# A change to a kernel

A Trainium2 kernel in Tile. Each change is traced through the code before it is run; then its result is given, and at the end why.

## The inputs

From the reference program:

~~~python
kernel_name = 'mk_vit_tower_d1_tok_img256_e98e00'
~~~

The reference program's inputs, by name, type and shape:

~~~text
x: float32 [4, 64, 512, 64]
L0_tok_W: float32 [256, 1152]
L0_attn_Wq: float32 [256, 256]
L0_attn_bq: float32 [256]
L0_attn_Wk: float32 [256, 256]
L0_attn_bk: float32 [256]
L0_attn_Wv: float32 [256, 256]
L0_attn_bv: float32 [256]
L0_attn_decay: float32 [256]
L0_attn_ln1_g: float32 [256]
L0_attn_ln1_b: float32 [256]
L0_attn_W1: float32 [1024, 256]
L0_attn_b1: float32 [1024]
L0_attn_W2: float32 [256, 1024]
L0_attn_b2: float32 [256]
L0_attn_ln2_g: float32 [256]
L0_attn_ln2_b: float32 [256]
L0_ffn_router_w: float32 [8, 256]
L0_ffn_w1: float32 [8, 256, 256]
L0_ffn_b1: float32 [8, 256]
L0_ffn_w2: float32 [8, 256, 256]
L0_ffn_b2: float32 [8, 256]
~~~

## The kernel

This version passes the check below.

~~~python
from contextlib import ExitStack
import numpy as np
import concourse.bass as bass
import concourse.tile as tile
from concourse import mybir
from concourse.bass import ds, ts
from concourse.masks import make_identity
from concourse._compat import with_exitstack
F32 = mybir.dt.float32
BF16 = mybir.dt.bfloat16
I32 = mybir.dt.int32
U32 = mybir.dt.uint32
AF = mybir.ActivationFunctionType
ALU = mybir.AluOpType
AX = mybir.AxisListType
SP = mybir.EngineType.SP
PSUM = bass.MemoryType.PSUM
P = 128
PATCH, STRIDE = 16, 8
NF = PATCH // 2 + 1
EPS = 1e-5
TERMS = list(range(NF)) + [NF + f for f in range(1, NF - 1)]
NT = len(TERMS)
J = STRIDE // 2
BQ, BK, BV, DEC, G1, B1, G2, B2, MB1 = 0, 2, 4, 6, 8, 10, 12, 14, 16
TT = 4
BLK = TT * P
GR = 256
NEXP = 8
ROW = 260
C_COEF = 0
C_TID = C_COEF + J * NT
C_IOTA = C_TID + TT
C_BASE = C_IOTA + NEXP
C_PADT = C_BASE + NEXP
C_N = C_PADT + 2
def sizes(tokens):
    cap = -(-tokens // GR) * GR + GR
    slots = 2 * tokens // GR + NEXP - 1
    return cap, slots
@with_exitstack
def vit_tower_kernel(
    ctx: ExitStack,
    tc: tile.TileContext,
    x: bass.AP,
    cst: bass.AP,
    wtok: bass.AP,
    wqkv: bass.AP,
    vecs: bass.AP,
    w1: bass.AP,
    w2: bass.AP,
    mb2: bass.AP,
    rw: bass.AP,
    ew: bass.AP,
    out: bass.AP,
    PER: int,
    VB: int,
):
    nc = tc.nc
    D = wtok.shape[1]
    C = wtok.shape[0] // (2 * NF)
    H = w1.shape[1]
    E = NEXP
    KD, KH = D // P, H // P
    XC = x.shape[1]
    NBLK = x.shape[0] // P
    TOK = NBLK * BLK
    N2 = BLK // VB // 2
    CAP, SLOTS = sizes(TOK)
    EW = ew.shape[1]
    LASTB = E * CAP // GR
    const = ctx.enter_context(tc.tile_pool(name="const", bufs=1))
    xpool = ctx.enter_context(tc.tile_pool(name="xp", bufs=3))
    dram = ctx.enter_context(tc.tile_pool(name="dram", bufs=1, space=bass.MemoryType.DRAM))
    xreg = dram.tile([E * CAP + GR, ROW], F32, name="xreg")
    def load_x(k):
        xt = xpool.tile([P, XC], F32, name="xt")
        nc.sync.dma_start(out=xt, in_=x[ts(k, P), :])
        return xt
    cs_sb = const.tile([P, cst.shape[1]], F32)
    nc.scalar.dma_start(out=cs_sb, in_=cst)
    wA = const.tile([P, J, D], F32)
    wB = const.tile([P, J, D], F32)
    wM = const.tile([P, J, D], F32)
    with tc.tile_pool(name="prep", bufs=1) as prep:
        wf = prep.tile([P, NT, D], F32)
        wv = wtok.rearrange("(r c) d -> c r d", c=C)
        for h in range(2):
            rows = slice(h * C, (h + 1) * C)
            nc.scalar.dma_start(out=wf[rows, 0:NF, :], in_=wv[:, 0:NF, :])
            nc.scalar.dma_start(out=wf[rows, NF:NT, :], in_=wv[:, NF + 1 : 2 * NF - 1, :])
        odd = prep.tile([P, J, D], F32)
        for j in range(J):
            for par, dst in ((0, wM), (1, odd)):
                for r in range(par, NT, 2):
                    c = C_COEF + j * NT + r
                    if r == par:
                        nc.vector.tensor_scalar(dst[:, j, :], wf[:, r, :], cs_sb[:, c : c + 1], None, ALU.mult)
                    else:
                        nc.vector.scalar_tensor_tensor(
                            dst[:, j, :], wf[:, r, :], cs_sb[:, c : c + 1], dst[:, j, :], ALU.mult, ALU.add
                        )
            nc.vector.scalar_tensor_tensor(wA[:, j, :], wM[:, j, :], 0.5, odd[:, j, :], ALU.mult, ALU.add)
            nc.vector.scalar_tensor_tensor(wB[:, j, :], wM[:, j, :], -0.5, odd[:, j, :], ALU.mult, ALU.add)
    vec = const.tile([P, vecs.shape[1]], F32)
    nc.scalar.dma_start(out=vec, in_=vecs)
    wqkv_sb = const.tile([P, 3, KD, D], F32)
    nc.scalar.dma_start(out=wqkv_sb, in_=wqkv.rearrange("w (k p) d -> p w k d", p=P))
    w1_sb = const.tile([P, KD, H], F32)
    nc.scalar.dma_start(out=w1_sb, in_=w1.rearrange("(k p) h -> p k h", p=P))
    w2_sb = const.tile([P, KH, D], F32)
    nc.scalar.dma_start(out=w2_sb, in_=w2.rearrange("(k p) d -> p k d", p=P))
    rw_sb = const.tile([P, KD, 32], F32)
    nc.gpsimd.memset(rw_sb, 0.0)
    nc.scalar.dma_start(out=rw_sb[:, :, 0:E], in_=rw.rearrange("(k p) e -> p k e", p=P))
    mb2_sb = const.tile([P, D], F32)
    nc.scalar.dma_start(out=mb2_sb, in_=mb2.partition_broadcast(P))
    ident = const.tile([P, P], F32)
    make_identity(nc, ident)
    before = const.tile([P, P], BF16)
    nc.gpsimd.memset(before, 1.0)
    nc.gpsimd.affine_select(
        before, before, pattern=[[1, P]], compare_op=ALU.is_gt, fill=0.0, base=0, channel_multiplier=-1
    )
    every = const.tile([P, P], BF16)
    nc.gpsimd.memset(every, 1.0)
    iota_e = cs_sb[:, C_IOTA : C_IOTA + E]
    starts = cs_sb[:, C_BASE + 1 : C_BASE + E]
    nidx = cs_sb[:, C_N : C_N + SLOTS]
    pad = const.tile([P, 2, ROW], F32)
    nc.gpsimd.memset(pad, 0.0)
    nc.gpsimd.tensor_copy(pad[:, :, D], cs_sb[:, C_PADT : C_PADT + 2])
    nc.gpsimd.memset(pad[:, :, D + 1 : D + 2], -1.0)
    pad_dma = nc.sync.dma_start(out=xreg[E * CAP : E * CAP + GR, :].rearrange("(p i) c -> p i c", i=2), in_=pad)
    tc.add_to_no_dep_group("scatter", pad_dma.ins)
    nc.sync.dma_start(out=out[TOK : TOK + GR, :].rearrange("(p i) d -> p i d", i=2), in_=pad[:, :, 0:D])
    tab = const.tile([P, SLOTS], F32)
    nc.vector.memset(tab, 0.0)
    cur = const.tile([P, E], F32, name="cur0")
    nc.vector.tensor_scalar(cur, cs_sb[:, C_BASE : C_BASE + E], float(GR), None, ALU.mult)
    filled = cs_sb[:, C_BASE : C_BASE + E]
    total = const.tile([P, 1], F32, name="total0")
    nc.vector.memset(total, 0.0)
    ones_e = const.tile([P, E], F32)
    nc.vector.memset(ones_e, 1.0)
    one = ctx.enter_context(tc.tile_pool(name="one", bufs=1))
    two = ctx.enter_context(tc.tile_pool(name="two", bufs=2))
    three = ctx.enter_context(tc.tile_pool(name="three", bufs=3))
    small = ctx.enter_context(tc.tile_pool(name="small", bufs=2))
    p_mm = ctx.enter_context(tc.tile_pool(name="p_mm", bufs=4, space=PSUM))
    p_tm = ctx.enter_context(tc.tile_pool(name="p_tm", bufs=3, space=PSUM))
    p_sm = ctx.enter_context(tc.tile_pool(name="p_sm", bufs=1, space=PSUM))
    def rsqrt(v, name):
        n = v.shape[1]
        half = small.tile([P, n], I32, name=f"{name}_i")
        nc.vector.tensor_scalar(half, v.bitcast(I32), 1, None, ALU.logical_shift_right)
        yi = small.tile([P, n], I32, name=f"{name}_y")
        nc.vector.tensor_scalar(yi, half, -1.0, float(0x5F3759DF), ALU.mult, ALU.add)
        y = yi.bitcast(F32)
        a = small.tile([P, n], F32, name=f"{name}_a")
        for _ in range(3):
            nc.vector.tensor_tensor(a, y, y, ALU.mult)
            nc.vector.scalar_tensor_tensor(a, a, -0.5, v, ALU.mult, ALU.mult)
            nc.vector.scalar_tensor_tensor(y, a, 1.5, y, ALU.add, ALU.mult)
        return y
    def stats(src):
        st = small.tile([P, TT, 6], F32, name="st")
        mv = small.tile([P, TT, 2], F32, name="mv")
        for t in range(TT):
            nc.vector.bn_stats(st[:, t, :], src[:, t, :])
            nc.vector.bn_aggr(mv[:, t, :], st[:, t, :])
        ve = small.tile([P, TT], F32, name="ve")
        nc.vector.tensor_scalar(ve, mv[:, :, 1], EPS, None, ALU.add)
        return mv, rsqrt(ve, "rs")
    def normalize(dst, src, mv, r):
        for t in range(TT):
            nc.vector.tensor_scalar(
                dst[:, t, 0:D], src[:, t, :], mv[:, t, 0:1], r[:, t : t + 1], ALU.subtract, ALU.mult
            )
    def to_features(src, natural, g=None, b=None):
        dst = three.tile([P, KD, BLK], F32, name="hT")
        for k in range(KD):
            ps = p_mm.tile([P, BLK], F32, name="mm")
            for t in range(TT):
                nc.tensor.transpose(ps[:, ts(t, P)], src[:, t, ts(k, P)], ident)
            o, i = dst[:, k, :], ps
            if not natural:
                o = o.rearrange("f (g p a) -> f g a p", g=2, a=2)
                i = ps.rearrange("f (g a p) -> f g a p", g=2, a=2)
            if g is None:
                nc.scalar.copy(o, i)
            else:
                nc.scalar.activation(
                    o, i, AF.Identity, bias=vec[:, b + k : b + k + 1], scale=vec[:, g + k : g + k + 1]
                )
        return dst
    def feature_mm(w, rhs, m):
        ps = p_mm.tile([P, BLK], F32, name="mm")
        for k in range(KD):
            nc.tensor.matmul(ps, lhsT=w[:, k, ts(m, P)], rhs=rhs[:, k, :], start=k == 0, stop=k == KD - 1)
        return ps
    class Block:
        def __init__(self, k):
            self.k = k
        def pairs(self):
            xt = load_x(self.k)
            ev = xt[:, 0 : J * VB * (N2 + 1)].rearrange("q (a n) -> q a n", n=N2 + 1)
            self.odd = xt[:, J * VB * (N2 + 1) :].rearrange("q (j a) -> q j a", j=J)
            od = self.odd.rearrange("q j (v n) -> q (j v) n", n=N2)
            self.dif = two.tile([P, 2, J, VB * N2], F32, name="dif")
            d = self.dif.rearrange("q w j (v n) -> q w (j v) n", n=N2)
            nc.gpsimd.tensor_tensor(d[:, 0], ev[:, :, 0:N2], od, ALU.subtract)
            nc.gpsimd.tensor_tensor(d[:, 1], od, ev[:, :, 1:], ALU.subtract)
        def tokens(self):
            def product(ps, d, g, wt):
                for j in range(J):
                    nc.tensor.matmul(ps, lhsT=d[:, j, ts(g, P)], rhs=wt[:, j, :], start=j == 0, stop=j == J - 1)
            self.h = h = three.tile([P, TT, D], F32, name="h")
            ps = p_tm.tile([P, 2, D], F32, name="tm")
            for g in range(2):
                product(ps[:, g, :], self.odd, g, wM)
            both = two.tile([P, 2, D], F32, name="both")
            nc.scalar.copy(both, ps)
            for g in range(2):
                ps = p_tm.tile([P, 2, D], F32, name="tm")
                product(ps[:, 0, :], self.dif[:, 0], g, wA)
                product(ps[:, 1, :], self.dif[:, 1], g, wB)
                nc.vector.tensor_tensor(
                    h[:, 2 * g : 2 * g + 2, :], ps, both[:, g : g + 1, :].to_broadcast([P, 2, D]), ALU.add
                )
        def norm1(self):
            mv, r1 = stats(self.h)
            v2 = small.tile([P, TT], F32, name="v2")
            nc.vector.tensor_tensor(v2, r1, r1, ALU.mult)
            nc.vector.tensor_tensor(v2, v2, mv[:, :, 1], ALU.mult)
            nc.vector.tensor_scalar(v2, v2, EPS, None, ALU.add)
            r2 = rsqrt(v2, "rt")
            nc.vector.tensor_tensor(r2, r2, r1, ALU.mult)
            self.r1 = small.tile([P, TT], F32, name="r1")
            nc.vector.tensor_copy(self.r1, r1)
            self.shift = small.tile([P, TT], F32, name="shift")
            nc.vector.scalar_tensor_tensor(self.shift, mv[:, :, 0], -1.0, r1, ALU.mult, ALU.mult)
            self.z = two.tile([P, TT, D], F32, name="z")
            normalize(self.z, self.h, mv, r2)
        def features1(self):
            self.hT = to_features(self.z, False, G1, B1)
        def qkv(self, carry):
            hT = self.hT
            ks = one.tile([P, KD, BLK], F32, name="ks")
            self.ret = mem = two.tile([P, KD, BLK], F32, name="mem")
            for m in range(KD):
                at = slice(m, m + 1)
                pk = feature_mm(wqkv_sb[:, 1], hT, m)
                nc.scalar.activation(ks[:, m, :], pk, AF.Identity, bias=vec[:, BK + m : BK + m + 1])
                pv = feature_mm(wqkv_sb[:, 2], hT, m)
                nc.vector.scalar_tensor_tensor(
                    ks[:, m, :], pv, vec[:, BV + m : BV + m + 1], ks[:, m, :], ALU.add, ALU.mult
                )
                nc.vector.tensor_tensor_scan(
                    mem[:, m, :],
                    vec[:, DEC + m : DEC + m + 1].to_broadcast([P, BLK]),
                    ks[:, m, :],
                    0.0 if self.k % PER == 0 else carry[:, at],
                    ALU.mult,
                    ALU.add,
                )
                nc.vector.tensor_copy(carry[:, at], mem[:, m, BLK - 1 : BLK])
                pq = feature_mm(wqkv_sb[:, 0], hT, m)
                nc.vector.scalar_tensor_tensor(
                    mem[:, m, :], pq, vec[:, BQ + m : BQ + m + 1], mem[:, m, :], ALU.add, ALU.mult
                )
        def norm2(self):
            h, x1 = self.h, two.tile([P, TT, D], F32, name="z")
            for g in range(2):
                ps = p_tm.tile([P, 2, D], F32, name="tm")
                for a in range(2):
                    for k in range(KD):
                        cols = self.ret[:, k, g * 2 * P + a : (g + 1) * 2 * P : 2]
                        nc.tensor.transpose(ps[:, a, ts(k, P)], cols, ident)
                for a in range(2):
                    t = 2 * g + a
                    nc.vector.scalar_tensor_tensor(
                        x1[:, t, :], h[:, t, :], self.r1[:, t : t + 1], ps[:, a, :], ALU.mult, ALU.add
                    )
            mv, r = stats(x1)
            for t in range(TT):
                nc.vector.scalar_tensor_tensor(
                    h[:, t, :], x1[:, t, :], self.shift[:, t : t + 1], h[:, t, :], ALU.add, ALU.add
                )
            normalize(x1, x1, mv, r)
            nc.gpsimd.tensor_tensor(h, h, mb2_sb.unsqueeze(1).to_broadcast([P, TT, D]), ALU.add)
            self.z = x1
        def features2(self):
            self.hT = to_features(self.z, True, G2, B2)
        def mlp1(self):
            self.aT = aT = one.tile([P, KH, BLK], F32, name="aT")
            for m in range(KH):
                ps = feature_mm(w1_sb, self.hT, m)
                nc.scalar.activation(aT[:, m, :], ps, AF.Relu, bias=vec[:, MB1 + m : MB1 + m + 1])
        def mlp2(self):
            h, aT = self.h, self.aT
            for t2 in range(TT // 2):
                ps = p_tm.tile([P, 2, D], F32, name="tm")
                for i in range(2):
                    for k in range(KH):
                        nc.tensor.matmul(
                            ps[:, i, :],
                            lhsT=aT[:, k, ts(t2 * 2 + i, P)],
                            rhs=w2_sb[:, k, :],
                            start=k == 0,
                            stop=k == KH - 1,
                        )
                nc.vector.tensor_tensor(h[:, ts(t2, 2), :], ps, h[:, ts(t2, 2), :], ALU.add)
        def norm3(self):
            h = self.h
            self.row = row = two.tile([P, TT, ROW], F32, name="row")
            mv, r = stats(h)
            normalize(row, h, mv, r)
            nc.gpsimd.tensor_tensor(h, h, row[:, :, 0:D], ALU.add)
            dma = nc.sync.dma_start(
                out=out[ts(self.k, BLK), :].rearrange("(g p a) d -> p g (a d)", g=2, a=2),
                in_=h.rearrange("p (g a) d -> p g (a d)", a=2),
            )
            tc.declare_no_dep(dma.ins, group="add", reason="no row of these tokens has been dispatched yet")
        def logits(self):
            tokT = to_features(self.row, True)
            lps = p_sm.tile([P, P], F32, name="sm")
            for k in range(KD):
                for t in range(TT):
                    nc.tensor.matmul(
                        lps[32 * t : 32 * t + 32, :],
                        lhsT=rw_sb[:, k, :],
                        rhs=tokT[:, k, ts(t, P)],
                        start=k == 0,
                        stop=k == KD - 1,
                    )
            lf = one.tile([P, P], F32, name="lf")
            nc.scalar.copy(lf, lps)
            lt = p_sm.tile([P, TT, 32], F32, name="sm")
            nc.tensor.transpose(lt.rearrange("p t e -> p (t e)"), lf, ident)
            self.lg = one.tile([P, TT, E], F32, name="lg")
            nc.vector.tensor_copy(self.lg, lt[:, :, 0:E])
        def route(self):
            nonlocal cur
            lg, row = self.lg, self.row
            mx = one.tile([P, TT, 8], F32, name="mx")
            ix = one.tile([P, TT, 8], U32, name="ix")
            for t in range(TT):
                nc.vector.max(mx[:, t, :], lg[:, t, :])
                nc.vector.max_index(ix[:, t, :], mx[:, t, :], lg[:, t, :])
            ef = one.tile([P, TT, 2], F32, name="ef")
            nc.vector.tensor_copy(ef, ix[:, :, 0:2])
            ex = one.tile([P, TT], F32, name="ex")
            nc.vector.tensor_tensor(ex, mx[:, :, 1], mx[:, :, 0], ALU.subtract)
            nc.scalar.activation(ex, ex, AF.Tanh, scale=0.5)
            wide = [P, TT, 2, E]
            oh = one.tile(wide, BF16, name="oh")
            nc.vector.tensor_tensor(
                oh,
                ef.unsqueeze(3).to_broadcast(wide),
                iota_e.unsqueeze(1).unsqueeze(1).to_broadcast(wide),
                ALU.is_equal,
            )
            ohs = one.tile([P, TT + 1, E], BF16, name="ohs")
            nc.vector.memset(ohs[:, TT, :], 0.0)
            nc.vector.tensor_tensor(ohs[:, 0:TT, :], oh[:, :, 0, :], oh[:, :, 1, :], ALU.add)
            ps = p_sm.tile([P, TT + 1, E], F32, name="sm")
            nc.tensor.matmul(ps, lhsT=before, rhs=ohs, start=True, stop=False)
            for t in range(TT):
                nc.tensor.matmul(
                    ps[:, t + 1 :, :],
                    lhsT=every,
                    rhs=ohs[:, t : t + 1, :].to_broadcast([P, TT - t, E]),
                    start=False,
                    stop=t == TT - 1,
                )
            rows = small.tile([P, TT + 1, E], F32, name="rows")
            nc.vector.tensor_tensor(rows, ps, cur.unsqueeze(1).to_broadcast([P, TT + 1, E]), ALU.add)
            cur = rows[:, TT, :]
            pick = one.tile(wide, F32, name="pick")
            nc.vector.tensor_tensor(pick, oh, rows[:, 0:TT, :].unsqueeze(2).to_broadcast(wide), ALU.mult)
            pf = one.tile([P, TT, 2], F32, name="pf")
            nc.vector.tensor_reduce(pf, pick, AX.X, ALU.add)
            pos = small.tile([P, TT, 2], I32, name="pos")
            nc.vector.tensor_copy(pos, pf)
            nc.vector.tensor_scalar(row[:, :, D + 2], ex, 0.5, 0.5, ALU.mult, ALU.add)
            nc.vector.tensor_scalar(row[:, :, D + 3], ex, -1.0, None, ALU.mult)
            nc.vector.tensor_copy(row[:, :, D + 1], ef[:, :, 0])
            nc.vector.tensor_scalar(row[:, :, D], cs_sb[:, C_TID : C_TID + TT], float(self.k * BLK), None, ALU.add)
            for t in range(TT):
                for i in range(2):
                    dma = nc.gpsimd.indirect_dma_start(
                        out=xreg,
                        out_offset=bass.IndirectOffsetOnAxis(ap=pos[:, t, i : i + 1], axis=0),
                        in_=row[:, t, :],
                        in_offset=None,
                    )
                    tc.declare_no_dep(dma.ins, group="scatter", reason="no row is written twice")
                    tc.declare_no_dep(dma.ins, group="load", reason="a row is read only after it is written")
                    tc.add_to_no_dep_group("scatter", dma.ins)
    def account(lo, hi, past=0.0):
        nonlocal filled, total
        q = small.tile([P, E], F32, name="q")
        nc.vector.tensor_scalar(q, cur, past, 1.0 / GR, ALU.add, ALU.mult)
        nc.vector.tensor_scalar(q, q, -255.0 / 512.0, None, ALU.add)
        nc.vector.tensor_scalar(q, q, 2.0**23, 2.0**23, ALU.add, ALU.subtract)
        new = one.tile([P, E], F32, name="new")
        nc.vector.tensor_tensor(new, q, filled, ALU.subtract)
        upto = one.tile([P, E], F32, name="upto")
        nc.vector.tensor_tensor_scan(upto, ones_e, new, total, ALU.mult, ALU.add)
        first = one.tile([P, E], F32, name="first")
        nc.vector.tensor_tensor(first, upto, new, ALU.subtract)
        w = hi - lo
        wide = [P, w, E]
        def over(a):
            return a.unsqueeze(1).to_broadcast(wide)
        rel = one.tile([P, w, E], F32, name="rel")
        is_in = one.tile([P, w, E], F32, name="is_in")
        nc.vector.tensor_tensor(rel, nidx[:, lo:hi].unsqueeze(2).to_broadcast(wide), over(first), ALU.subtract)
        nc.vector.tensor_tensor(is_in, rel, over(new), ALU.is_lt)
        nc.vector.scalar_tensor_tensor(is_in, rel, 0.0, is_in, ALU.is_ge, ALU.mult)
        nc.vector.tensor_tensor(rel, rel, over(filled), ALU.add)
        nc.vector.scalar_tensor_tensor(rel, rel, -float(LASTB), is_in, ALU.add, ALU.mult)
        found = one.tile([P, w], F32, name="found")
        nc.vector.tensor_reduce(found, rel, AX.X, ALU.add)
        nc.vector.tensor_tensor(tab[:, lo:hi], tab[:, lo:hi], found, ALU.add)
        filled, total = q, upto[:, E - 1 : E]
        keep = small.tile([P, 1], F32, name="keep")
        nc.vector.tensor_copy(keep, total)
        total = keep
    def entries(lo, hi):
        n = hi - lo
        code = one.tile([P, n], F32, name="code")
        nc.vector.tensor_scalar(code, tab[:, lo:hi], float(LASTB), None, ALU.add)
        wide = [P, n, E - 1]
        ge = one.tile(wide, F32, name="ge7")
        nc.vector.tensor_tensor(
            ge, code.unsqueeze(2).to_broadcast(wide), starts.unsqueeze(1).to_broadcast(wide), ALU.is_ge
        )
        ex = small.tile([P, n], F32, name="gexp")
        nc.vector.tensor_reduce(ex, ge, AX.X, ALU.add)
        at = small.tile([P, 2, n], I32, name="at")
        nc.vector.tensor_scalar(at[:, 0, :], code, float(GR), None, ALU.mult)
        nc.vector.tensor_scalar(at[:, 1, :], ex, float(P), None, ALU.mult)
        return [(at, ex, i) for i in range(n)]
    def load_group(entry):
        at, ex, i = entry
        first = nc.values_load(
            at[0:1, 0, i : i + 1],
            engines=[SP],
            min_val=0,
            max_val=E * CAP,
            skip_runtime_bounds_check_because="a row block's number is at most that of the padding's",
        )
        wrow = nc.values_load(
            at[0:1, 1, i : i + 1],
            engines=[SP],
            min_val=0,
            max_val=(E - 1) * P,
            skip_runtime_bounds_check_because="it counts at most E - 1 starts",
        )
        xg = three.tile([P, 2, ROW], F32, name="xg")
        dma = nc.sync.dma_start(out=xg, in_=xreg[ds(first, GR), :].rearrange("(p i) c -> p i c", i=2))
        tc.add_to_no_dep_group("load", dma.ins)
        wg = three.tile([P, EW], F32, name="wg")
        nc.sync.dma_start(out=wg, in_=ew[ds(wrow, P), :])
        return xg, wg, ex[:, i : i + 1]
    def expert(xg, wg, ex):
        gate = small.tile([P, 2], F32, name="gate")
        nc.vector.scalar_tensor_tensor(gate, xg[:, :, D + 1], ex, xg[:, :, D + 3], ALU.is_equal, ALU.mult)
        nc.vector.tensor_tensor(gate, gate, xg[:, :, D + 2], ALU.add)
        tid = small.tile([P, 2], I32, name="tid")
        nc.vector.tensor_copy(tid, xg[:, :, D])
        ps = p_mm.tile([P, KD, GR], F32, name="mm")
        for k in range(KD):
            for i in range(2):
                nc.tensor.transpose(ps[:, k, ts(i, P)], xg[:, i, ts(k, P)], ident)
        xT = two.tile([P, KD, GR], F32, name="xT")
        nc.scalar.copy(xT, ps)
        ps = p_mm.tile([P, KD, GR], F32, name="mm")
        ge = two.tile([P, KD, GR], F32, name="ge")
        for m in range(KD):
            for k in range(KD):
                nc.tensor.matmul(
                    ps[:, m, :], lhsT=wg[:, k * D + m * P : k * D + (m + 1) * P], rhs=xT[:, k, :],
                    start=k == 0, stop=k == KD - 1,
                )
            c = 5 * D + m
            nc.scalar.activation(ge[:, m, :], ps[:, m, :], AF.Gelu, bias=wg[:, c : c + 1])
        ps = p_tm.tile([P, 2, D], F32, name="tm")
        for i in range(2):
            for k in range(KD):
                nc.tensor.matmul(
                    ps[:, i, :], lhsT=ge[:, k, ts(i, P)], rhs=wg[:, (2 + k) * D : (3 + k) * D],
                    start=k == 0, stop=k == KD - 1,
                )
        y = three.tile([P, 2, D], F32, name="y")
        nc.vector.tensor_tensor(y, ps, wg[:, 4 * D : 5 * D].unsqueeze(1).to_broadcast([P, 2, D]), ALU.add)
        first = None
        for i in range(2):
            nc.vector.tensor_scalar(y[:, i, :], y[:, i, :], gate[:, i : i + 1], None, ALU.mult)
            dma = nc.gpsimd.indirect_dma_start(
                out=out,
                out_offset=bass.IndirectOffsetOnAxis(ap=tid[:, i : i + 1], axis=0),
                in_=y[:, i, :],
                in_offset=None,
                compute_op=ALU.add,
            )
            if first is not None:
                tc.declare_no_dep(dma.ins, first, reason="an expert has no token twice")
            first = dma.ins
            tc.add_to_no_dep_group("add", dma.ins)
    ready = []
    loaded = []
    def group():
        if loaded:
            args = loaded.pop(0)
            if ready:
                loaded.append(load_group(ready.pop(0)))
            expert(*args)
    def load_some():
        while ready and len(loaded) < 2:
            loaded.append(load_group(ready.pop(0)))
    listed = 0
    front = back = None
    ahead = Block(0)
    ahead.pairs()
    carry = None
    for k in range(NBLK + 1):
        front, back = (ahead if k < NBLK else None), front
        load_some()
        if front:
            if k % PER == 0:
                carry = one.tile([P, KD], F32, name="carry")
            front.tokens()
            front.norm1()
        if back:
            back.mlp1()
        if k + 1 < NBLK:
            ahead = Block(k + 1)
            ahead.pairs()
        if front:
            front.features1()
        group()
        if front:
            front.qkv(carry)
        if back:
            back.mlp2()
            back.norm3()
        if front:
            front.norm2()
        group()
        if back:
            back.logits()
            back.route()
        group()
        if front:
            front.features2()
        if back:
            done = back.k + 1
            account(max(0, 4 * done - 11), min(4 * done, SLOTS))
            upto = max(0, 4 * done - 7)
            if upto > listed:
                ready += entries(listed, upto)
                listed = upto
        group()
    while loaded or ready:
        load_some()
        group()
    ends = one.tile([P, E], I32, name="ends")
    nc.vector.tensor_copy(ends, cur)
    for e in range(E):
        end = nc.values_load(
            ends[0:1, e : e + 1],
            engines=[SP],
            min_val=0,
            max_val=E * CAP - GR,
            skip_runtime_bounds_check_because="an expert has each token once, and a region one row block more",
        )
        dma = nc.sync.dma_start(out=xreg[ds(end, GR), :].rearrange("(p i) c -> p i c", i=2), in_=pad)
        tc.declare_no_dep(dma.ins, group="scatter", reason="no row is written twice")
        tc.declare_no_dep(dma.ins, group="load", reason="a row is read only after it is written")
        tc.add_to_no_dep_group("scatter", dma.ins)
    account(4 * NBLK - 7, SLOTS, GR - 1.0)
    ready += entries(listed, SLOTS)
    load_some()
    while loaded:
        group()
        load_some()
def _constants(tokens):
    cap, slots = sizes(tokens)
    t = np.arange(PATCH)[:, None]
    f = np.arange(NF)[None, :]
    a = 2 * np.pi * ((t * f) % PATCH) / PATCH
    full = np.concatenate([np.cos(a), -np.sin(a)], axis=1) / np.sqrt(PATCH)
    full = full[:STRIDE, TERMS].copy()
    full[:, 0::2] *= 2
    coef = np.repeat(full.reshape(2, J * NT), P // 2, axis=0)
    p = np.arange(P)[:, None]
    i = np.arange(TT)[None, :]
    tid = i // 2 * 2 * P + 2 * p + i % 2
    ones = np.ones((P, 1))
    e = np.arange(NEXP)[None, :]
    padt = tokens + 2 * p + np.arange(2)[None, :]
    parts = [coef, tid, ones * e, ones * e * (cap // GR), padt, ones * np.arange(slots)[None, :]]
    return np.concatenate(parts, axis=1).astype(np.float32)
def kernel(**inputs):
    import concourse.bacc as bacc
    from concourse.bass_utils import run_bass_kernel_spmd
    a = {k.removeprefix("L0_"): np.asarray(v) for k, v in inputs.items()}
    def columns(v):
        return v.reshape(-1, P).T
    def by_partition(w):
        e, d, f = w.shape
        return w.reshape(e, d // P, P, f).transpose(0, 2, 1, 3).reshape(e, P, d // P * f)
    vecs = [
        columns(a[f"attn_{n}"])
        for n in ("bq", "bk", "bv", "decay", "ln1_g", "ln1_b", "ln2_g", "ln2_b", "b1")
    ]
    B, C, T, V = a["x"].shape
    VB = BLK // (T // STRIDE)
    xs = a["x"].reshape(B, C, T // STRIDE, 2, J, V // VB, VB).transpose(0, 5, 3, 1, 4, 6, 2)
    edge = a["x"][:, :, T - 1].reshape(B, C, V // VB, VB).transpose(0, 2, 1, 3)
    edge = np.broadcast_to(edge[:, :, None, :, None, :, None], (*xs.shape[:-1], 1))
    rows = B * V // VB * P
    even = np.concatenate([xs[..., 0::2], edge], axis=-1).reshape(rows, -1)
    xs = np.concatenate([even, xs[..., 1::2].reshape(rows, -1)], axis=1)
    D = a["tok_W"].shape[0]
    TOK = B * V * (T // STRIDE)
    E = a["ffn_w1"].shape[0]
    ew = np.concatenate(
        [
            by_partition(a["ffn_w1"]),
            by_partition(a["ffn_w2"]),
            np.broadcast_to(a["ffn_b2"][:, None, :], (E, P, D)),
            a["ffn_b1"].reshape(E, D // P, P).transpose(0, 2, 1),
        ],
        axis=2,
    )
    given = {
        "x": xs,
        "cst": _constants(TOK),
        "wtok": a["tok_W"].T,
        "wqkv": np.stack([a["attn_Wq"].T, a["attn_Wk"].T, a["attn_Wv"].T]),
        "vecs": np.concatenate(vecs, axis=1),
        "w1": a["attn_W1"].T,
        "w2": a["attn_W2"].T,
        "mb2": a["attn_b2"],
        "rw": a["ffn_router_w"].T,
        "ew": ew.reshape(E * P, -1),
    }
    nc = bacc.Bacc("TRN2", target_bir_lowering=False, num_devices=1)
    arrays, args = {}, []
    for name, v in given.items():
        arrays[f"in_{name}"] = np.ascontiguousarray(v)
        args.append(nc.dram_tensor(f"in_{name}", v.shape, F32, kind="ExternalInput").ap())
    args.append(nc.dram_tensor("out_0", (TOK + GR, D), F32, kind="ExternalOutput").ap())
    with tile.TileContext(nc) as tc:
        vit_tower_kernel(tc, *args, V // VB, VB)
    r = run_bass_kernel_spmd(nc, [arrays], core_ids=[0])
    return r.results[0]["out_0"][:TOK].reshape(B, TOK // B, D)
~~~

## The check

Each version is built for the chip and then run in the instruction-level simulator with its race detector on. The run must end, and the outputs must be finite and agree with the reference within bounds. A version can fail by a data race, a semaphore race, a deadlock, NaN or inf, wrong values, a read of memory that it has not written, or a refusal by the build. The simulator fills memory that was never written with NaN and refuses most reads of bytes that still belong to an earlier tile. Tile gives a tile its slot at its first write; tiles of one tag take their slots in the order in which the code first writes them, while other ready work may be reordered; a deadlock over slots is found when the kernel is built.

## Change 1, to the kernel above

~~~diff
--- before.py
+++ after.py
@@ -146,6 +146,7 @@
     one = ctx.enter_context(tc.tile_pool(name="one", bufs=1))
     two = ctx.enter_context(tc.tile_pool(name="two", bufs=2))
     three = ctx.enter_context(tc.tile_pool(name="three", bufs=3))
+    four = ctx.enter_context(tc.tile_pool(name="four", bufs=4))
     small = ctx.enter_context(tc.tile_pool(name="small", bufs=2))
     p_mm = ctx.enter_context(tc.tile_pool(name="p_mm", bufs=4, space=PSUM))
     p_tm = ctx.enter_context(tc.tile_pool(name="p_tm", bufs=3, space=PSUM))
@@ -163,15 +164,18 @@
             nc.vector.scalar_tensor_tensor(a, a, -0.5, v, ALU.mult, ALU.mult)
             nc.vector.scalar_tensor_tensor(y, a, 1.5, y, ALU.add, ALU.mult)
         return y
-    def stats(src):
+    def stats(src, twice=False):
         st = small.tile([P, TT, 6], F32, name="st")
         mv = small.tile([P, TT, 2], F32, name="mv")
         for t in range(TT):
             nc.vector.bn_stats(st[:, t, :], src[:, t, :])
             nc.vector.bn_aggr(mv[:, t, :], st[:, t, :])
-        ve = small.tile([P, TT], F32, name="ve")
-        nc.vector.tensor_scalar(ve, mv[:, :, 1], EPS, None, ALU.add)
-        return mv, rsqrt(ve, "rs")
+        n = 2 if twice else 1
+        ve = small.tile([P, n * TT], F32, name=f"ve{n}")
+        nc.vector.tensor_scalar(ve[:, 0:TT], mv[:, :, 1], EPS, None, ALU.add)
+        if twice:
+            nc.vector.tensor_scalar(ve[:, TT:], mv[:, :, 1], 1.0 + EPS, EPS * EPS, ALU.mult, ALU.add)
+        return mv, rsqrt(ve, f"rs{n}")
     def normalize(dst, src, mv, r):
         for t in range(TT):
             nc.vector.tensor_scalar(
@@ -229,19 +233,12 @@
                     h[:, 2 * g : 2 * g + 2, :], ps, both[:, g : g + 1, :].to_broadcast([P, 2, D]), ALU.add
                 )
         def norm1(self):
-            mv, r1 = stats(self.h)
-            v2 = small.tile([P, TT], F32, name="v2")
-            nc.vector.tensor_tensor(v2, r1, r1, ALU.mult)
-            nc.vector.tensor_tensor(v2, v2, mv[:, :, 1], ALU.mult)
-            nc.vector.tensor_scalar(v2, v2, EPS, None, ALU.add)
-            r2 = rsqrt(v2, "rt")
-            nc.vector.tensor_tensor(r2, r2, r1, ALU.mult)
-            self.r1 = small.tile([P, TT], F32, name="r1")
-            nc.vector.tensor_copy(self.r1, r1)
+            mv, r = stats(self.h, True)
+            self.r1 = r[:, 0:TT]
+            self.z = two.tile([P, TT, D], F32, name="z")
+            normalize(self.z, self.h, mv, r[:, TT:])
             self.shift = small.tile([P, TT], F32, name="shift")
-            nc.vector.scalar_tensor_tensor(self.shift, mv[:, :, 0], -1.0, r1, ALU.mult, ALU.mult)
-            self.z = two.tile([P, TT, D], F32, name="z")
-            normalize(self.z, self.h, mv, r2)
+            nc.vector.scalar_tensor_tensor(self.shift, mv[:, :, 0], -1.0, self.r1, ALU.mult, ALU.mult)
         def features1(self):
             self.hT = to_features(self.z, False, G1, B1)
         def qkv(self, carry):
@@ -322,8 +319,10 @@
                 in_=h.rearrange("p (g a) d -> p g (a d)", a=2),
             )
             tc.declare_no_dep(dma.ins, group="add", reason="no row of these tokens has been dispatched yet")
+        def features3(self):
+            self.hT = to_features(self.row, True)
         def logits(self):
-            tokT = to_features(self.row, True)
+            tokT = self.hT
             lps = p_sm.tile([P, P], F32, name="sm")
             for k in range(KD):
                 for t in range(TT):
@@ -462,14 +461,14 @@
         xg = three.tile([P, 2, ROW], F32, name="xg")
         dma = nc.sync.dma_start(out=xg, in_=xreg[ds(first, GR), :].rearrange("(p i) c -> p i c", i=2))
         tc.add_to_no_dep_group("load", dma.ins)
-        wg = three.tile([P, EW], F32, name="wg")
+        wg = four.tile([P, EW], F32, name="wg")
         nc.sync.dma_start(out=wg, in_=ew[ds(wrow, P), :])
         return xg, wg, ex[:, i : i + 1]
-    def expert(xg, wg, ex):
-        gate = small.tile([P, 2], F32, name="gate")
+    def turn(xg, wg, ex):
+        gate = four.tile([P, 2], F32, name="gate")
         nc.vector.scalar_tensor_tensor(gate, xg[:, :, D + 1], ex, xg[:, :, D + 3], ALU.is_equal, ALU.mult)
         nc.vector.tensor_tensor(gate, gate, xg[:, :, D + 2], ALU.add)
-        tid = small.tile([P, 2], I32, name="tid")
+        tid = four.tile([P, 2], I32, name="tid")
         nc.vector.tensor_copy(tid, xg[:, :, D])
         ps = p_mm.tile([P, KD, GR], F32, name="mm")
         for k in range(KD):
@@ -477,6 +476,8 @@
                 nc.tensor.transpose(ps[:, k, ts(i, P)], xg[:, i, ts(k, P)], ident)
         xT = two.tile([P, KD, GR], F32, name="xT")
         nc.scalar.copy(xT, ps)
+        return xT, wg, gate, tid
+    def expert1(xT, wg, gate, tid):
         ps = p_mm.tile([P, KD, GR], F32, name="mm")
         ge = two.tile([P, KD, GR], F32, name="ge")
         for m in range(KD):
@@ -485,8 +486,11 @@
                     ps[:, m, :], lhsT=wg[:, k * D + m * P : k * D + (m + 1) * P], rhs=xT[:, k, :],
                     start=k == 0, stop=k == KD - 1,
                 )
+        for m in range(KD):
             c = 5 * D + m
             nc.scalar.activation(ge[:, m, :], ps[:, m, :], AF.Gelu, bias=wg[:, c : c + 1])
+        return ge, wg, gate, tid
+    def expert2(ge, wg, gate, tid):
         ps = p_tm.tile([P, 2, D], F32, name="tm")
         for i in range(2):
             for k in range(KD):
@@ -494,7 +498,7 @@
                     ps[:, i, :], lhsT=ge[:, k, ts(i, P)], rhs=wg[:, (2 + k) * D : (3 + k) * D],
                     start=k == 0, stop=k == KD - 1,
                 )
-        y = three.tile([P, 2, D], F32, name="y")
+        y = two.tile([P, 2, D], F32, name="y")
         nc.vector.tensor_tensor(y, ps, wg[:, 4 * D : 5 * D].unsqueeze(1).to_broadcast([P, 2, D]), ALU.add)
         first = None
         for i in range(2):
@@ -510,53 +514,51 @@
                 tc.declare_no_dep(dma.ins, first, reason="an expert has no token twice")
             first = dma.ins
             tc.add_to_no_dep_group("add", dma.ins)
-    ready = []
-    loaded = []
-    def group():
-        if loaded:
-            args = loaded.pop(0)
-            if ready:
-                loaded.append(load_group(ready.pop(0)))
-            expert(*args)
+    ready, loaded, turned, half = [], [], [], []
     def load_some():
         while ready and len(loaded) < 2:
             loaded.append(load_group(ready.pop(0)))
+    def group():
+        if half:
+            expert2(*half.pop(0))
+        if turned:
+            half.append(expert1(*turned.pop(0)))
+        if loaded:
+            turned.append(turn(*loaded.pop(0)))
+        load_some()
     listed = 0
+    carry = const.tile([P, KD], F32, name="carry")
     front = back = None
     ahead = Block(0)
     ahead.pairs()
-    carry = None
-    for k in range(NBLK + 1):
-        front, back = (ahead if k < NBLK else None), front
-        load_some()
-        if front:
-            if k % PER == 0:
-                carry = one.tile([P, KD], F32, name="carry")
-            front.tokens()
-            front.norm1()
+    for k in range(-1, NBLK + 1):
         if back:
             back.mlp1()
-        if k + 1 < NBLK:
-            ahead = Block(k + 1)
-            ahead.pairs()
+        if k + 2 < NBLK:
+            later = Block(k + 2)
+            later.pairs()
         if front:
             front.features1()
-        group()
-        if front:
+            group()
             front.qkv(carry)
         if back:
             back.mlp2()
             back.norm3()
         if front:
             front.norm2()
+        if k + 1 < NBLK:
+            ahead.tokens()
+            ahead.norm1()
+        if back:
+            back.features3()
         group()
         if back:
             back.logits()
-            back.route()
-        group()
         if front:
             front.features2()
+        group()
         if back:
+            back.route()
             done = back.k + 1
             account(max(0, 4 * done - 11), min(4 * done, SLOTS))
             upto = max(0, 4 * done - 7)
@@ -564,7 +566,8 @@
                 ready += entries(listed, upto)
                 listed = upto
         group()
-    while loaded or ready:
+        back, front, ahead = front, ahead, later
+    while ready or loaded or turned or half:
         load_some()
         group()
     ends = one.tile([P, E], I32, name="ends")
@@ -584,9 +587,8 @@
     account(4 * NBLK - 7, SLOTS, GR - 1.0)
     ready += entries(listed, SLOTS)
     load_some()
-    while loaded:
+    while ready or loaded or turned or half:
         group()
-        load_some()
 def _constants(tokens):
     cap, slots = sizes(tokens)
     t = np.arange(PATCH)[:, None]
~~~

### Trace

1. Hunks in order.
 - New SBUF pool `four`, bufs=4.
 - `stats(src, twice)`: tag `ve` becomes `ve1`/`ve2`, and the rsqrt tags become `rs1_*`/`rs2_*`, width 4 or 8.
 - `norm1`: one eight-column rsqrt; `self.r1` is a slice of `rs2_y`; tags `v2`, `rt_*` and `r1` go.
 - `features3` is split from `logits`, handing over through `self.hT`.
 - `wg`, `gate`, `tid` move to `four`; `y` goes from three slots to two.
 - `expert` is split into `turn`, `expert1`, `expert2`, with both Gelus after both matmul groups.
 - `group` becomes a pipeline with lists `turned` and `half`.
 - `carry` moves to `const`.
 - The block loop starts at -1, runs `tokens`/`norm1` one block early and `pairs` two early, and rotates `back, front, ahead`.
 - Drain loops cover all four lists.

2. Is the new norm1 arithmetic the same? Before: r1² = 1/(v+e), and the factor was r1·rsqrt(v·r1²+e). Its square is 1/(v + e(v+e)) = 1/(v(1+e)+e²). Now `ve[:, TT:]` holds `mv*(1.0+EPS) + EPS*EPS`. The formulas agree, and at v=0 the input is 1e-10, still positive. `ve2` is written in columns 0:4 and 4:8 before `rsqrt` reads all 8, and `n = v.shape[1]` gives 8.

3. Does `self.r1` outlive its slot now that the copy is gone? `rs2_y` is written only by the `twice` call, once per block. Block k+1 gets it in iteration k, after `front.norm2()` of block k, and uses it in iteration k+1's `norm2`. Two slots cover that. `shift` has the same span. `rs1_y` serves norm2 and norm3, each consumed by the following `normalize`; `mv` is read for `shift` before another `stats`.

4. The first trips. k=-1: back and front are None; `later=Block(1)`, pairs; `ahead=Block(0)` runs tokens and norm1. Rotation gives (None, B0, B1). k=0: pairs for B2, features1/qkv/norm2 for B0, tokens/norm1 for B1; rotation gives (B0, B1, B2). Every `dif`, `odd`, `h`, `z` is written before its reader.

5. The last trips. At k=NBLK-2 no new `later` is made, so it remains B(NBLK-1). Rotation leaves front=ahead=B(NBLK-1). At k=NBLK-1 the `ahead.tokens` guard is false, and rotation leaves back, front and ahead all B(NBLK-1). So at k=NBLK `front` is not None as it was before: features1, qkv, norm2 and features2 run a second time on the block being finished. Does this damage its output?

6. Order at k=NBLK on that object: `back.mlp1()` reads the right hT from features2 and fills `aT`. Then `front.features1()` replaces `self.hT`, using `self.z`, the newest `z` tile. qkv makes a new `mem` and alters `carry`, which nothing useful reads later. `back.mlp2()` uses `aT` and `h`, both intact. `norm3` writes `row`, completes `h` and starts the output DMA. Only then does `front.norm2()` change `h`; Tile orders this write behind the DMA's read, since the exemption names only group `add`. `self.r1` and `self.shift` are still the latest tiles of their tags. `features3` next sets hT from `row`, `logits` reads it, and the extra `features2` replaces hT only afterwards. `route` uses `lg` and `row`. The repetition is wasted work on finite values; no output byte comes from it.

7. Slot counts over a middle iteration. `hT`, 3 slots: features1, features3, features2; the last lives until the next mlp1, before the fourth allocation. `z`, 2 slots: norm2's x1, then the next block's norm1 z; features2 reads x1, features1 reads z, and each is finished before its slot returns. `h`, 3 slots: at `ahead.tokens` the back block has finished norm3, leaving at most front plus ahead live. `dif`, 2 slots: pairs(k+2) coexists with k+1, while k was consumed in the previous iteration. `xt`, 3 slots: two live. `aT`, `ks`, `lg` are opened and closed inside one iteration. No cycle over slots appears.

8. The expert pipeline. `group` runs expert2 first, then expert1, turn, load. After it, half 1 + turned 1 + loaded 2 hold four `wg`; the next load follows the next expert2, so four slots suffice. `xg` has two loaded tiles and dies in `turn`: three slots. `gate`/`tid`: two or three live of four. `xT` and `ge` have their previous reader emitted before their next writer. `y` is written and sent within expert2, and reuse must wait for its DMAs.

9. Do `at` and `gexp`, two slots, survive the lag? done=2 lists e0; done=3 lists e1-e4 and its last group loads e1,e2. In done=4 three groups turn e1,e2,e3; e5-e8 are listed; the fourth turns e4. The batch of done=5 comes after e1-e4 are all turned. The final batch of 14 entries follows a complete drain.

10. PSUM in expert1: with D=256 and GR=256 the tile is 2·256·4 = 2048 bytes, one bank. Group m=0 finishes before m=1 starts. Per the Trainium skill's PSUM page, `first_mm` clears bits and not data, so the m=0 sums survive for the later Gelu. `sm` with one slot: lps, lt and the route tile each have their reader emitted before the next.

11. DRAM order. Entries still name only full row blocks, so a scatter exempt from earlier loads touches other rows. Loads follow the scatters that filled them. expert2's adds keep their program order and dependencies; only the pair within one expert is exempt. A norm3 write precedes routing of its tokens. The padding writes come after the drain, and the partial-block loads after them.

12. `carry`: block 0 and each k % PER == 0 use 0.0, then the copy writes it, so no unwritten byte is read. Growth in space: one wg of 5128 bytes minus one y of 2048, plus small tiles. A rough sum for H=1024 and a 2080-column x is about 201,000 bytes against about 208 KiB, outside 5 KiB.

13. Weighing. The riskiest change is the stale `ahead` at the tail, repeating the last block. It is closed by `mlp1` before `features1`, `norm3`'s DMA before the second `norm2`, and `features3` before `logits`. The four-deep `wg` lifetime exactly fills its pool and is closed by expert2 standing first in `group`. No fault follows, so a pass is forecast.

Verdict before the run: it passes the check (chance of passing: 88 in 100).

### Result

The version passed the check.

## Why change 1 passed

A near version read memory that it had not written, or went out of bounds:

~~~text
RuntimeError: Attempt to read data for sbuf tensor carry_17942 (id: 2586) accessed memory that's potentially conflicting with
  - carry_13382 (line 544, id: 1929)
~~~

From that version to this one:

~~~diff
--- before.py
+++ after.py
@@ -528,5 +528,5 @@
         load_some()
     listed = 0
-    carry = None
+    carry = const.tile([P, KD], F32, name="carry")
     front = back = None
     ahead = Block(0)
@@ -541,6 +541,4 @@
             front.features1()
             group()
-            if k % PER == 0:
-                carry = one.tile([P, KD], F32, name="carry")
             front.qkv(carry)
         if back:
~~~

The weak place is the tail. No new `later` exists after the last block, so at k=NBLK `front` is still Block(NBLK-1), and `if front:` runs its `qkv(carry)` a second time. NBLK is a multiple of PER, while `self.k` is NBLK-1. With PER above 1 the scan therefore takes `carry[:, at]` instead of 0.0.

In the near version, `if k % PER == 0:` tested the loop's k. At NBLK it made a fresh `one.tile` that nothing had written, and the scan read it before `tensor_copy(carry[:, at], ...)`. The message says that a read of `carry_17942` met bytes of `carry_13382`. These are likely the tail's tile and the last real one.

Here `carry = const.tile([P, KD], F32, name="carry")` is one tile, written by every earlier block, so the repeat reads finite old values. The deciding rule, that the simulator refuses most reads of a new tile whose bytes still belong to an earlier tile, comes from the check and the message.

The repeat stays harmless to the output. `mlp1` precedes `features1`, `norm3` issues the output DMA before `norm2` changes `h`, and `features3` and `logits` precede the extra `features2`.

On a chip. No chip run of this version is shown, and a pass in the simulator leaves that open.

The trace in hindsight. The forecast was right. Steps 5 and 6 decided it: they found the repeated last block and showed its work cannot reach the output. Step 12 closed the near version's fault by noting that the single `carry` is written after block 0, but it did not link this to the repeat, and step 13 left it out of the closing lines. Recounted: 1282 columns make `wg` 5128 bytes, `y` is 2048, four `wg` are held, and the final batch is 4·NBLK+7 minus 4·NBLK-7, which is 14. Step 12's total of about 201,000 bytes was a rough sum. The build's success settles the space and slot doubts.

To carry over. When a block loop is re-pipelined by rotating references, run the trip past the last block by hand. Check whether a stale block runs again, and whether a tile allocated on the loop's index is read under a condition on the block's own index.
